# A change to a kernel

A Trainium2 kernel in Tile. Each change is traced through the code before it is run; then its result is given, and at the end why.

## The inputs

From the reference program:

~~~python
kernel_name = 'mk_sandwich_d1_jaxref_r8_52352d'
_drawn_inputs = setup_inputs
def setup_inputs(seed: int=0):
    np.random.seed(seed)
    _w = jnp.asarray
    def _L0_attn_setup():
        import jax, jax.numpy as jnp
        import numpy as np
        import math
        B, T, E = (2, 256, 256)
        G, QPG, D = (4, 4, 128)
        def sinusoidal_pe(t, d, dtype):
            pos = jnp.arange(t, dtype=jnp.float32)[:, None]
            i = jnp.arange(0, d, 2, dtype=jnp.float32)
            inv_freq = jnp.exp(-(jnp.log(10000.0) * i / d))
            ang = pos * inv_freq
            pe = jnp.zeros((t, d), dtype=jnp.float32)
            pe = pe.at[:, 0::2].set(jnp.sin(ang)).at[:, 1::2].set(jnp.cos(ang))
            return pe.astype(dtype)
        key = jax.random.key(seed)
        ks = jax.random.split(key, 6)
        s = lambda fan_in: 1.0 / math.sqrt(fan_in)
        return {'x': jax.random.normal(ks[0], (B, T, E), dtype=jnp.float32), 'wq': jax.random.uniform(ks[1], (E, G * QPG * D), jnp.float32, -s(E), s(E)), 'bq': jax.random.uniform(ks[2], (G * QPG * D,), jnp.float32, -s(E), s(E)), 'wkv': jax.random.uniform(ks[3], (E, 2 * G * D), jnp.float32, -s(E), s(E)), 'bkv': jax.random.uniform(ks[4], (2 * G * D,), jnp.float32, -s(E), s(E)), 'wo': jax.random.uniform(ks[5], (G * QPG * D, E), jnp.float32, -s(G * QPG * D), s(G * QPG * D))}
    _L0_attn_in = _L0_attn_setup()
    def _L0_ffn_setup():
        import jax, jax.numpy as jnp
        import numpy as np
        H = 256
        F = 176
        E = 64
        TOP_K = 6
        CAP = 64
        SCALE = 1.0
        F_SH = 2 * F
        B, S = (1, 256)
        key = jax.random.key(seed)
        ks = jax.random.split(key, 8)
        s = 0.02
        return {'hidden_states': jax.random.normal(ks[0], (B, S, H), jnp.float32), 'gate_w': jax.random.normal(ks[1], (E, H), jnp.float32) * s, 'w_gate': jax.random.normal(ks[2], (E, H, F), jnp.float32) * s, 'w_up': jax.random.normal(ks[3], (E, H, F), jnp.float32) * s, 'w_down': jax.random.normal(ks[4], (E, F, H), jnp.float32) * s, 'sh_gate': jax.random.normal(ks[5], (F_SH, H), jnp.float32) * s, 'sh_up': jax.random.normal(ks[6], (F_SH, H), jnp.float32) * s, 'sh_down': jax.random.normal(ks[7], (H, F_SH), jnp.float32) * s}
    _L0_ffn_in = _L0_ffn_setup()
    _d = {'L0_attn_x': _L0_attn_in['x'], 'L0_attn_wq': _L0_attn_in['wq'], 'L0_attn_bq': _L0_attn_in['bq'], 'L0_attn_wkv': _L0_attn_in['wkv'], 'L0_attn_bkv': _L0_attn_in['bkv'], 'L0_attn_wo': _L0_attn_in['wo'], 'L0_ffn_gate_w': _L0_ffn_in['gate_w'], 'L0_ffn_w_gate': _L0_ffn_in['w_gate'], 'L0_ffn_w_up': _L0_ffn_in['w_up'], 'L0_ffn_w_down': _L0_ffn_in['w_down'], 'L0_ffn_sh_gate': _L0_ffn_in['sh_gate'], 'L0_ffn_sh_up': _L0_ffn_in['sh_up'], 'L0_ffn_sh_down': _L0_ffn_in['sh_down']}
    _x0 = _d['L0_attn_x']
    _d['L0_attn_x'] = jax.random.normal(jax.random.fold_in(jax.random.key(seed), 1), (8, 512, 256), dtype=_x0.dtype)
    del _x0
    return _d
def setup_inputs(seed=0):
    import zlib
    import numpy as np
    out = dict(_drawn_inputs(seed))
    spreads = {}
    factors = {'L0_attn_bq': 2.822,
     'L0_ffn_gate_w': 3.506,
     'L0_ffn_w_gate': 2.861,
     'L0_ffn_w_up': 2.748,
     'L0_ffn_w_down': 2.758}
    for name, (base, spread) in spreads.items():
        noise = np.random.default_rng([zlib.crc32(name.encode()), seed]).standard_normal(out[name].shape)
        drawn = base * np.exp(spread * noise) if base else spread * noise
        out[name] = jnp.asarray(drawn.astype(out[name].dtype))
    for name, factor in factors.items():
        out[name] = (out[name] * factor).astype(out[name].dtype)
    return out
~~~

## The kernel

This version passes the check below. Parts that the changes do not touch are left out, as marked.

~~~python
import itertools
import math
from contextlib import ExitStack
import concourse.bass as bass
import concourse.tile as tile
from concourse import mybir
from concourse._compat import with_exitstack
from concourse.bass import ds, ts
from concourse.masks import make_identity
F32 = mybir.dt.float32
U32 = mybir.dt.uint32
I32 = mybir.dt.int32
# ... lines 13 to 16 left out
P = 128
B, T, E = 8, 512, 256
NT = B * T
NI = T // P
BS = 32
HALF = P // 2
NB = 5
NC = E // P
G, QPG, D = 4, 4, 128
NH = G * QPG
NX, F, TOPK, CAP = 64, 176, 6, 64
FC = F // 2
NM = NX // 2
FSH = 2 * F
SH_CHUNKS = [(0, 128), (128, 128), (256, 96)]
EPS = 1e-5
NEG = -3.0e38
BIG = 3.0e38
ROW = E + NX
WARM = 14
# ... lines 37 to 42 stand in the diff
    nc = tc.nc
    PSUM = bass.MemoryType.PSUM
    const = ctx.enter_context(tc.tile_pool(name="const", bufs=1))
# ... lines 46 to 52 stand in the diff
    x1_d = dram.tile([NT, E], F32, tag="x1_d", name="x1_d")
    xg_d = dram.tile([ET_ROWS + 1, ROW], F32, tag="xg_d", name="xg_d")
# ... lines 55 to 60 stand in the diff
    nc.gpsimd.memset(mhalf, -0.5)
    mhalf_abs = const.tile([P, NI], F32, tag="mhalf_abs", name="mhalf_abs")
    nc.gpsimd.memset(mhalf_abs, 0.5)
    def norm_scales(tiles, name):
        n = len(tiles)
        st = small.tile([P, n, 6], F32, tag="st", name=f"st_{name}")
        for i in range(n):
            nc.vector.bn_stats(st[:, i, :], tiles[i])
# ... lines 69 to 83 left out
        nc.scalar.activation(dst, src, AF.Identity, bias=shift[:, i : i + 1], scale=rs[:, i : i + 1])
# ... lines 85 to 114 left out
    with ExitStack() as part:
        def pool(name, bufs):
            return part.enter_context(tc.tile_pool(name=name, bufs=bufs))
        wpool = pool("weights", 1)
        p1 = pool("p1", 1)
        p2 = pool("p2", 2)
        p3 = pool("p3", 2)
        ET = mybir.EngineType
        order = ExitStack()
        order.enter_context(tc.manual_schedule(engines={ET.PE, ET.DVE, ET.Activation, ET.Pool, ET.SP}))
# ... lines 125 to 128 left out
        def load_x(b):
            t = p2.tile([P, NI, E], F32, tag="x", name=f"x_{b}")
            rows = x[ts(b, T), :].rearrange("(i p) e -> p i e", p=P)
# ... lines 132 to 145 left out
        bq_sb = load(bq_t, [D, NH], "bq_sb")
        pe_sb = load(pe_t, [D, T], "pe_sb")
        bv_sb = load(bv.rearrange("(g d) -> d g", d=D), [D, G], "bv_sb")
        wq_sb = [load(wq[:, ts(g, QPG * D)].rearrange("(c p) n -> p c n", p=P), [P, NC, QPG * D], f"wq_sb{g}")
# ... lines 150 to 152 left out
        for half, (t, w) in enumerate(((sg_sb, sh_gate_t), (su_sb, sh_up_t))):
# ... lines 154 to 157 left out
        for n, (f0, fw) in enumerate(SH_CHUNKS):
# ... lines 159 to 172 left out
        for half in range(2):
# ... lines 174 to 203 left out
        NK = B * NH
        seqs = {}
        live = {}
        po = {}
        def prepare(b):
            s = seqs[b] = {"kt": {}, "v": {}}
            def rows():
# ... lines 211 to 218 left out
            def turn():
                if 0 < b <= EARLY + 1:
                    blocks = p1.tile([P, NI, NC, NI, BS], F32, tag="y", name=f"xb_a{b}")
                    def rows():
                        s["rows"] = p1.tile([P, NI, NC, NI, BS], F32, tag="y", name=f"xr_a{b}")
                        return s["rows"]
                    exchange_rows(rows, s["xn"], blocks, exr_d[0])
                    return
                s["xnt"] = p2.tile([P, NC, T], F32, tag="xnt", name=f"xnt_{b}")
                transpose_rows(s["xnt"], s["xn"], f"a{b}")
            def sort():
                s["xnt"] = p2.tile([P, NC, T], F32, tag="xnt", name=f"xnt_{b}")
                for c in range(NC):
                    nc.gpsimd.tensor_copy(as_taken(s["xnt"][:, c, :], s["rows"]), in_order(s["rows"], c))
            yield rows
            yield scales
            yield normal
            yield turn
            if 0 < b <= EARLY + 1:
# ... lines 238 to 244 stand in the diff
            nc.vector.scalar_tensor_tensor(kt, pk, bk_sb[:, g : g + 1], pe_sb, ALU.add, ALU.add)
        def values(b, g, n):
# ... lines 247 to 253 stand in the diff
                                     start=c == 0, stop=c == NC - 1, skip_group_check=True)
            on_act(s["v"][g][:, ts(n, 2), :], pv)
        def group_step(k):
            b, n = divmod(k, NH)
            g, step = n // QPG + 1, n % QPG
            b, g = (b, g) if g < G else (b + 1, 0)
            if b == B:
# ... lines 261 to 265 left out
        def units_of(k):
            b, n = divmod(k, NH)
            g, m = divmod(n, NI)
# ... lines 269 to 271 left out
        halves = {}
        def queries(k):
            half, pair = divmod(k, 2)
            b, n = divmod(half, 2 * G)
            g, inner = divmod(n, 2)
# ... lines 277 to 283 stand in the diff
                                     rhs=seqs[b]["xnt"][:, c, :].rearrange("p (u v) -> p u v", v=P)[:, cols, :],
                                     start=c == 0, stop=c == NC - 1, skip_group_check=True)
            for n in range(2):
                h = 2 * pair + n
                nc.vector.scalar_tensor_tensor(
# ... lines 289 to 294 stand in the diff
            nc.gpsimd.memset(flat, 0.0)
            by_rows[k], first = [], 0
            for n, _ in units_of(k)[3]:
                w = key_blocks(n) * P
                by_rows[k].append(flat[:, first : first + 2 * w].rearrange("p (r c t) -> p r c t", r=2, t=BS))
                first += 2 * w
# ... lines 301 to 304 left out
        def blocks_of(k, q):
# ... lines 306 to 308 left out
            first = NI * (end - key_blocks(row // 2))
            return weighed[k % 2].rearrange("p j a r t -> p (j a) r t")[:, first : first + row + 1, r, :]
        def scores(k, q):
            b, g, m, _ = units_of(k)
            if k not in live:
                live[k] = {"least": small.tile([P, NI], F32, tag="least", name=f"least_{k}"),
                           "total": small.tile([P, NI], F32, tag="total", name=f"total_{k}")}
# ... lines 316 to 336 left out
        def placed(k):
            first = 0
            for n, end in units_of(k)[3]:
                count = key_blocks(n)
                yield n, end, first, count
                first += count
        def turned(k):
# ... lines 344 to 348 left out
            for h in range(QPG):
                nc.sync.dma_start(out=ex[:, h, :].rearrange("(a s) f -> s a f", s=BS),
                                  in_=eb[ts(h, BS)].rearrange("s a j r t -> s a (j r t)"))
            while readings:
                readings.pop()()
            l = live[k]
            l["et"] = p2.tile([P, QPG, NB, HALF], F32, tag="et", name=f"et_{k}")
            nc.sync.dma_start(out=l["et"].rearrange("s h j f -> s (h j f)"), in_=ex.rearrange("p h f -> p (h f)"))
            while next_rows:
                next_rows.pop()()
        def turned_at_once(k, evictions=(on_act, on_dve) * 2):
            l = live[k]
            et = l["et"] = p2.tile([P, QPG, NB, HALF], F32, tag="et", name=f"et_{k}")
            rows = et.rearrange("p h j (r t) -> p (j r) h t", t=BS)
            terms = [by_rows[k][u][:, r, ts(j, NI), :].rearrange("p c t -> p (c t)")
                     for u, (_, _, _, count) in enumerate(placed(k)) for j in range(count) for r in range(2)]
            for n in range(0, len(terms), NI):
                some = terms[n : n + NI]
                pt = ps_s.tile([P, NI, QPG, BS], F32, tag="s", name=f"pe_{k}_{n}")
                for at, e in enumerate(some):
                    nc.tensor.transpose(pt[:, at, :, :].rearrange("p h t -> p (h t)"), e, ident)
                evictions[n // NI](rows[:, n : n + len(some), :, :], pt[:, : len(some), :, :])
# ... lines 371 to 377 stand in the diff
                                     start=j == 0, stop=j == count - 1, skip_group_check=True)
            if k % 2 == 0:
                results[k // 2] = {i: p2.tile([D, QPG, P], F32, tag="ao", name=f"ao_{k}_{i}", bufs=3)
                                   for i in tiles_at(k // 2)}
            bias = bv_sb[:, g : g + 1]
            for n, _, _, _ in placed(k):
                ao = results[k // 2][n // 2][:, :, ts(n % 2, HALF)]
                if k == NK - 1 and n < NI:
                    nc.vector.tensor_scalar_add(ao, pav[:, :, n % 2, :], bias)
                else:
                    nc.scalar.activation(ao, pav[:, :, n % 2, :], AF.Identity, bias=bias)
# ... lines 389 to 391 left out
        def project(j, i):
            b, n = divmod(j, 2 * G)
            if n == 0 and i == 0:
                po[b] = [ps_o.tile([P, 2, E], F32, tag=f"o{n}", name=f"po_{b}_{n}") for n in range(2)]
            ao = results[j].pop(i)
# ... lines 397 to 399 left out
        def projections(k):
            j, odd = divmod(k, 2)
            j -= 2
            if j < 0:
                return
            if j % (2 * G) == 2 * G - 1:
                tiles = () if odd else tiles_at(j)
            else:
                tiles = tiles_at(j)[odd : odd + 1]
            for i in tiles:
                project(j, i)
        keyed = [None]
        def keys_at(b):
            return sorting[:, ts(b % 2, CAP + T // 2)]
        def best(dst, src):
            for r in range(0, CAP, 8):
                nc.vector.max(dst[:, r : r + 8], src)
                if r + 8 < CAP:
                    nc.vector.match_replace(out=src, in_to_replace=dst[:, r : r + 8], in_values=src,
                                            imm_value=0.0)
# ... lines 420 to 426 stand in the diff
            nc.vector.tensor_reduce(most, pg, AX.X, ALU.max, negate=True)
            sc = p1.tile([P, NI, NX], F32, tag="sc", name=f"sc_{b}")
            total = small.tile([P, NI], F32, tag="gtotal", name=f"gtotal_{b}")
            for i in range(NI):
                nc.scalar.activation(sc[:, i, :], pg[:, i, :], AF.Exp, bias=most[:, i : i + 1],
                                     accum_out=total[:, i : i + 1])
            yield
            recip = small.tile([P, NI], F32, tag="grecip", name=f"grecip_{b}")
            nc.vector.reciprocal(recip, total)
            top = small.tile([P, NI, 8], F32, tag="top", name=f"top_{b}")
            left = p1.tile([P, NI, NX], F32, tag="sc", name=f"left_{b}")
# ... lines 438 to 443 left out
            for i in range(NI):
                nc.vector.match_replace(out=left[:, i, :], in_to_replace=top[:, i, :],
                                        in_values=xg[:, i, E:ROW], imm_value=-2.0)
            chosen = p1.tile([P, NI, NX], BF16, tag="chosen", name=f"chosen_{b}")
# ... lines 448 to 454 stand in the diff
                        nc.tensor.matmul(pp[:, i, :], lhsT=w, rhs=chosen[:, j, :], start=n == 0,
                                         stop=n == len(terms) - 1)
                base = table["base"]
                at = table["places"] = p1.tile([P, NI, NX], F32, tag="sc", name=f"places_{b}")
                nc.vector.tensor_add(at, pp[:, :NI, :], base.unsqueeze(1).to_broadcast([P, NI, NX]))
                nc.vector.tensor_mul(at, at, chosen)
                if b + 1 < B:
                    table["base"] = p1.tile([P, NX], F32, tag="base", name=f"base_{b + 1}", bufs=2)
                    nc.vector.tensor_add(table["base"], base, pp[:, NI, :])
                nc.sync.dma_start(out=rows_of(lxg_d, b * T - ET_ROWS)[:, :, :ROW], in_=xg)
                nc.sync.dma_start(out=rows_of(lxg_d, b * T - ET_ROWS)[:, :, ROW:], in_=at)
                yield
# ... lines 467 to 473 stand in the diff
            if b == 0:
                keyed[0] = keys_at(0)
                nc.gpsimd.memset(keyed[0][:, :CAP], 0.0)
            now = keyed[0]
            nc.vector.scalar_tensor_tensor(now[:, CAP:], keyrow, float(-b * T), pc.rearrange("p j t -> p (j t)"),
                                           ALU.add, ALU.mult)
            keyed[0] = keys_at(b + 1)
# ... lines 481 to 487 stand in the diff
            nc.vector.tensor_copy(both[:, CAP:], pm)
            first = p1.tile([NX, CAP], F32, tag="first", name="first")
            yield
# ... lines 491 to 497 stand in the diff
            none = p1.tile([P, NM], F32, tag="none", name="none")
            nc.vector.tensor_scalar(none, pk, 0.0, own, ALU.is_equal, ALU.mult)
            row = p1.tile([P, NM], F32, tag="row", name="row")
            nc.vector.tensor_scalar(row, pk, 0.0, float(ET_ROWS - NT), ALU.is_equal, ALU.mult)
            nc.vector.tensor_sub(row, row, pk)
            idx = p1.tile([P, NM, 2], U32, tag="idx", name="idx")
            nc.vector.tensor_scalar_add(idx[:, :, 0], row, float(NT))
            nc.vector.scalar_tensor_tensor(idx[:, :, 1], row, offs, none, ALU.add, ALU.add)
            table["idx"], table["first"] = idx, first
        def free_slots():
            first, both = table["first"], p1.tile([NX, 2 * CAP], F32, tag="both", name="taken")
            nc.vector.tensor_scalar(both[:, :CAP], first, 0.0, None, ALU.is_gt)
            taken = p1.tile([NX, 1], F32, tag="taken", name="taken_sum")
            nc.vector.tensor_reduce(taken, both[:, :CAP], AX.X, ALU.add)
            nc.vector.tensor_scalar(both[:, CAP:], ident[:NX, :NX], taken, None, ALU.mult)
            onesf = p1.tile([NX, P], F32, tag="onesf", name="onesf")
            nc.vector.memset(onesf, 1.0)
# ... lines 515 to 521 stand in the diff
            nc.vector.tensor_copy(table["base"], pf[:, 0, :])
            any_ = p1.tile([1, NM], F32, tag="any", name="any")
            nc.vector.tensor_reduce(any_, pf[0:1, 1, :].rearrange("o (m k) -> o m k", k=2), AX.X, ALU.max)
            yield
            lst = p1.tile([1, 1 + NM], F32, tag="lst", name="lst")
            nc.vector.tensor_reduce(lst[:, 0:1], any_, AX.X, ALU.add)
            nc.vector.tensor_scalar(lst[:, 0:1], lst[:, 0:1], -1.0, 0.0, ALU.add, ALU.max)
            nc.vector.tensor_mul(any_, any_, turn)
            for r in range(0, NM, 8):
                nc.vector.max(lst[:, 1 + r : 9 + r], any_)
                if r + 8 < NM:
# ... lines 533 to 535 left out
            work = table["work"] = p1.tile([1, 1 + NM], I32, tag="work", name="work")
            nc.vector.tensor_copy(work[:, 0:1], lst[:, 0:1])
            nc.vector.tensor_scalar(lst[:, 1:], lst[:, 1:], -1.0, float(NM), ALU.mult, ALU.add)
            nc.vector.tensor_scalar_min(work[:, 1:], lst[:, 1:], float(NM - 1))
# ... lines 540 to 546 left out
        def load_gate_up(key):
            l, queue = pairs[key], nc.sync if key == "late" else nc.scalar
            m = l["m"]
            l["wgu"] = p3.tile([P, 2, 2, 2, F], F32, name=f"wgu_{key}", **l.get("wgu_at", {"tag": "wgu"}))
            for k, w in enumerate((w_gate, w_up)):
                queue.dma_start(out=l["wgu"][:, :, k, :, :].rearrange("p e c f -> p e (c f)"),
                                in_=w[ds(m * 2, 2)].rearrange("e (p c) f -> p e (c f)", p=P))
        def load_down(key):
            l, queue = pairs[key], nc.sync if key == "late" else nc.scalar
            m = l["m"]
            l["wd"] = p3.tile([FC, 2, 2, E], F32, name=f"wd_{key}", **l.get("wd_at", {"tag": "wd"}))
            queue.dma_start(out=l["wd"].rearrange("p e c h -> p e (c h)"),
                            in_=w_down[ds(m * 2, 2)].rearrange("e (p c) h -> p e (c h)", p=FC))
        def turn_rows(key):
            l = pairs[key]
            pt = ps_s.tile([P, 2, P], F32, tag="s", name=f"ptx_{key}")
            rows = l["gx"][:, :E].rearrange("s (p c) -> s c p", c=2)
            for c in range(2):
                nc.tensor.transpose(pt[:, c, :], rows[:, c, :], ident)
            l["gxt"] = p3.tile([P, 2, P], F32, tag="gxt", name=f"gxt_{key}")
            on_dve(l["gxt"], pt)
            l["gw"] = p3.tile([P, 2], F32, tag="gw", name=f"gw_{key}", bufs=4)
# ... lines 569 to 575 stand in the diff
                                     rhs=l["wgu"][:, e, :, c, :], start=c == 0, stop=c == 1)
            l["hid"] = p3.tile([P, F], F32, tag="xhid", name=f"hid_{key}")
            nc.scalar.activation(l["hid"], pgu[:, 0, :], AF.Tanh, scale=0.5)
            l["pgu"] = pgu
# ... lines 580 to 585 stand in the diff
            l = pairs[key]
            pt = ps_s.tile([P, 2, P], F32, tag="s", name=f"pth_{key}")
            cols = l["hid"].rearrange("s (p c) -> s c p", c=2)
            for c in range(2):
                nc.tensor.transpose(pt[:FC, c, :], cols[:, c, :], ident)
            l["ht"] = p3.tile([FC, 2, P], F32, tag="ht", name=f"ht_{key}")
# ... lines 592 to 598 stand in the diff
                                     rhs=l["wd"][:, e, c, :], start=c == 0, stop=c == 1)
            dd = l["dd"] = p3.tile([P, E], F32, tag="dd", name=f"dd_{key}", bufs=3)
            if key == "late":
                on_act(dd, pd)
                return
            for e in range(2):
                rows = slice(e * CAP, (e + 1) * CAP)
                nc.scalar.mul(dd[rows, :], pd[rows, :], l["gw"][rows, e : e + 1])
        def scatter(m):
            nc.gpsimd.indirect_dma_start(
                out=y_d[:, :], out_offset=bass.IndirectOffsetOnAxis(ap=table["idx"][:, m, 1:2], axis=0),
                in_=pairs.pop(m)["dd"], in_offset=None, compute_op=ALU.add)
        def marks(m, scores, places_, name, pool, tag):
            at = small.tile([P, 2, NI, 2], F32, tag="at", name=f"at_{name}")
            for n, t in enumerate((places_, scores)):
                nc.vector.tensor_copy(at[:, n, :, :], t[:, :, ds(m * 2, 2)])
            t = pool.tile([P, 2, NI, 2, CAP], F32, tag=tag, name=f"marks_{name}")
            shape = [P, NI, 2, CAP]
            nc.vector.tensor_tensor(t[:, 0], at[:, 0].unsqueeze(3).to_broadcast(shape),
# ... lines 618 to 620 left out
        def gather(key, parts):
# ... lines 622 to 627 left out
            gxt = pairs[key]["gxt"] = p3.tile([P, 2, P], F32, tag="gxt", name=f"gxt_{key}")
            on_dve(gxt, pt)
        def turn_scores(marked, name, pool, tag, bufs=None):
# ... lines 631 to 671 left out
        def finish(b, tags):
            ys = [q.tile([P, NI, E], F32, tag=tag, name=f"y{n}_{b}") for n, (q, tag) in enumerate(tags[:2])]
            for k in range(2):
                nc.scalar.dma_start(out=ys[k], in_=rows_of(y_d, k * (ET_ROWS + CAP) + b * T))
# ... lines 676 to 679 left out
                nc.gpsimd.tensor_add(ys[0][:, i, :], ys[0][:, i, :], ys[1][:, i, :])
            yield
            yield
            yield from output(b, ys[0], x1)
        def residual(b, q, tag):
# ... lines 685 to 693 stand in the diff
                    nc.tensor.matmul(py[i // 2][:, i % 2, :], lhsT=hid[:fw, n, ts(i, P)], rhs=sd_sb[:fw, n, :],
                                     start=n == 2 and i % 2 == 0, stop=False, skip_group_check=True)
            def late(py):
                l["y"] = p1.tile([P, NI, E], F32, tag="y", name=f"y_{b}")
                for i in range(NI):
                    nc.tensor.matmul(py[i // 2][:, i % 2, :], lhsT=l["gt"][:, ts(i, P)], rhs=l["dd"], start=False,
                                     stop=True, skip_group_check=True)
                    if i % 2:
                        on_act(l["y"][:, i - 1 : i + 1, :], py[i // 2])
                nc.sync.dma_start(out=rows_of(ly_d, b * T - ET_ROWS), in_=l["y"])
# ... lines 704 to 713 stand in the diff
                    pgu.append(pp)
                if fw < P:
                    l["lg"] = p1.tile([NX, T], F32, tag="y", name=f"lg_{b}")
                    on_act(l["lg"][: NX // 2, :], pgu[0][fw:, :])
                    on_act(l["lg"][NX // 2 :, :], pgu[1][fw:, :])
# ... lines 719 to 725 stand in the diff
                yield
                if b != B - 2 or n == 2:
                    todo.pop(n)()
                    yield
            if b >= B - 2:
                return
            def products(i, py, first, last):
                for n, (f0, fw) in enumerate(SH_CHUNKS):
                    nc.tensor.matmul(py, lhsT=hid[:fw, n, ts(i, P)], rhs=sd_sb[:fw, n, :], start=first and n == 0,
# ... lines 735 to 741 stand in the diff
                    if b >= EARLY:
                        nc.tensor.matmul(py[:, k, :], lhsT=l["gt"][:, ts(i, P)], rhs=l["dd"], start=False, stop=True,
                                         skip_group_check=True)
                on_act(y[:, ts(n, 2), :], py)
            yield
            nc.sync.dma_start(out=rows_of(y_d, b * T) if b < EARLY else rows_of(ly_d, b * T - ET_ROWS), in_=y)
            yield
        def feed_forward(b):
            xt, sums = seqs[b]["x"], po.pop(b)
# ... lines 751 to 757 left out
            def residual_sums():
                mv, rs = l.pop("scales")
                shift = shifts(mv, rs, f"o{b}") if b < EARLY else None
# ... lines 761 to 767 left out
            def store():
                (nc.scalar if b < EARLY else nc.sync).dma_start(out=rows_of(x1_d, b * T), in_=xt)
            def rows():
                mv, rs = l.pop("scales")
                l["xg"] = p1.tile([P, NI, ROW], F32, tag="xg", name=f"xg_{b}")
                shift = shifts(mv, rs, f"f{b}") if b < EARLY else None
                for i in range(NI):
                    if b < EARLY and i % 2:
# ... lines 776 to 778 left out
            def turn():
                if b < EARLY - 1:
                    l["xt2"] = p1.tile([P, NI, NC, NI, BS], F32, tag="xt2", name=f"xt2_{b}")
                    blocks = p1.tile([P, NI, NC, NI, BS], F32, tag="xn", name=f"xb_f{b}")
                    exchange_rows(lambda: l["xt2"], l["xg"], blocks, exr_d[1])
                    return
                l["xt2"] = p1.tile([P, NC, T], F32, tag="xt2", name=f"xt2_{b}")
                transpose_rows(l["xt2"], l["xg"], f"f{b}")
            def gate():
# ... lines 788 to 794 stand in the diff
            steps = {
                "2D": copies, "3M": lambda: scales(l["o"], "o"), "4A": residual_sums,
                "5M": lambda: scales(xt, "f"), "5B": store, "6A": rows,
                "6M": turn, "7A": shared_gate, "7B": go("f"), "8A": gate,
                "8D": go("r"), "9D": go("r"),
            }
            if b < B - 2:
                steps |= {"9A": go("f"), "9B": go("f"), "11A": go("f"), "11B": go("f")}
            if b < EARLY:
                steps |= {"10A": go("r"), "10D": go("r", 2),
                          "11D": go("r", 2), "12A": go("f"), "12D": go("r", 2), "13A": go("f"), "13D": go("r", 2)}
                if b == EARLY - 1:
                    steps["6D"] = steps.pop("6M")
                    return steps
                steps["7M"], steps["7D"] = steps.pop("7A"), steps.pop("7B")
                expert, choose = steps["9A"], steps.pop("8D")
# ... lines 811 to 835 left out
        def last_part(before, spare):
# ... lines 837 to 844 left out
            xt2 = p2.tile([P, NC, T], F32, tag="rows", name=f"xt2_{b}")
# ... lines 846 to 885 left out
            py = l["py"] = [ps_o.tile([P, 2, E], F32, tag=f"o{n}", name=f"py_{b}_{n}") for n in range(2)]
# ... lines 887 to 896 left out
                nc.tensor.matmul(py[i // 2][:, i % 2, :], lhsT=gt[:, ts(i, P)], rhs=pairs["late"]["dd"],
                                 start=False, stop=True, skip_group_check=True)
# ... lines 899 to 915 left out
            y = p2.tile([P, NI, E], F32, tag="xnt", name=f"y_{b}")
# ... lines 917 to 926 left out
        EARLY_TAGS = [(p3, "wgu"), (p3, "wd")]
        def finish_early():
            rows = [finish(b, EARLY_TAGS + [[(p1, "xn"), (p2, "xnt")][b % 2]]) for b in range(EARLY)]
# ... lines 930 to 947 left out
        def side(s, place):
            behind.pop(f"{s}{place}", lambda: None)()
# ... lines 950 to 952 left out
        for k in range(NK):
            b, s = divmod(k, NH)
            active = k >= EARLY * NH + 14
            if k == NK - 5:
                rows_at(NK - 2)
                rows_at(NK - 1)
            scores(k, 3)
            scores(k, 2)
            if s == 6 and b <= EARLY:
                ahead = prepare(b + 1)
                next_rows.append(next(ahead))
            if 0 <= k - 1 < NK - 2:
                turned(k - 1)
            if twice and not finishing:
# ... lines 967 to 972 stand in the diff
            weigh(k)
# ... lines 974 to 999 stand in the diff
                table["m"] = nc.values_load(work[0:1, 1:2], (ET.DVE, ET.SP), min_val=0, max_val=NM - 1)
                pairs["late"] = {"m": table["m"], "wgu_at": {"tag": "wgu_late", "bufs": 1},
                                 "wd_at": {"tag": "wd_late", "bufs": 1}}
                load_gate_up("late")
            if k == FIRST_FREE + 2:
                load_down("late")
            if s == 2 and b:
                behind = feed_forward(b - 1)
            side(s, "D")
            if s == 6 and b == EARLY + 1:
                ahead = prepare(b + 1)
            if s in ((6, 8, 9) if b == EARLY + 1 else (10,) if b <= EARLY else ()):
                next(ahead)()
            group_step(k)
            twice = active and k > EARLY * NH + NH
            if twice and not finishing:
                next(routed, None)
            if finishing and k < NK - 1:
                next(routed, None)
# ... lines 1019 to 1029 left out
        with tc.For_i(0, table["rest"], 1) as n:
# ... lines 1031 to 1033 left out
            load_down("late")
            parts, gts = [], []
            for b in range(EARLY, B):
                q, tag = [(p1, "hid"), (wpool, "e0"), (wpool, "e1")][b - EARLY]
                xg = q.tile([P, NI, LROW], F32, tag=tag, name=f"rest_xg_{b}")
                nc.sync.dma_start(out=xg, in_=rows_of(lxg_d, b * T - ET_ROWS))
                q, tag = [(p1, "y"), (p2, "x"), (p1, "xt2")][b - EARLY]
                mark, marked = marks(m, xg[:, :, E:ROW], xg[:, :, ROW:], f"rest_{b}", q, tag)
                parts.append((xg, mark))
                gts.append(turn_scores(marked, f"rest_{b}", p2, *(("kt",) if b > EARLY else ("gt", 1))))
            gather("late", parts)
            gate_up("late")
            gate_up_hidden("late")
            turn_hidden("late")
            down("late")
            for i in range(NI):
                nc.tensor.matmul(sums[i // 2][:, i % 2, :], lhsT=gts[-1][:, ts(i, P)], rhs=pairs["late"]["dd"],
                                 start=False, stop=True, skip_group_check=True)
            for b in range(EARLY, B - 1):
# ... lines 1053 to 1059 stand in the diff
                for _ in output(b, y, residual(b, p1, "xn")):
                    pass
        with tc.manual_schedule(engines={ET.PE, ET.DVE, ET.Activation, ET.Pool, ET.SP}):
            last_output(sums, *last)
def _positions():
    import numpy as np
    f = np.float32
    inv = np.exp(-(np.log(f(10000.0)) * np.arange(0, D, 2, dtype=f) / f(D))).astype(f)
    ang = np.arange(T, dtype=f)[:, None] * inv
    pe = np.zeros((T, D), f)
    pe[:, 0::2], pe[:, 1::2] = np.sin(ang), np.cos(ang)
    return pe.T
def kernel(**inputs):
# ... lines 1073 to 1076 left out
    bkv = a["L0_attn_bkv"].reshape(G, 2, D)
# ... lines 1078 to 1105 left out
~~~

## The check

Each version is built for the chip and then run in the instruction-level simulator with its race detector on. The run must end, and the outputs must be finite and agree with the reference within bounds. A version can fail by a data race, a semaphore race, a deadlock, NaN or inf, wrong values, a read of memory that it has not written, or a refusal by the build. The simulator fills memory that was never written with NaN and refuses most reads of bytes that still belong to an earlier tile. Tile gives a tile its slot at its first write; tiles of one tag take their slots in the order in which the code first writes them, while other ready work may be reordered; a deadlock over slots is found when the kernel is built.

## Change 1, to the kernel above

~~~diff
--- before.py
+++ after.py
@@ -37,6 +37,8 @@
 EARLY = 5
 ET_ROWS = EARLY * T
 LROW = ROW + NX
+TH = T // 2
+JOINED_FROM, JOINED_TO = 2, (EARLY + 1) * G
 @with_exitstack
 def sandwich_kernel(ctx, tc, x, wq, bq_t, wkv, bk_t, bv, wo, gate_wt, w_gate, w_up, w_down,
                     sh_gate_t, sh_up_t, sh_down_t, pe_t, out):
@@ -46,7 +48,8 @@
     dram = ctx.enter_context(tc.tile_pool(name="dram", bufs=1, space=bass.MemoryType.DRAM))
     small = ctx.enter_context(tc.tile_pool(name="small", bufs=4))
     ps_s = ctx.enter_context(tc.tile_pool(name="ps_s", bufs=3, space=PSUM))
-    ps_m = ctx.enter_context(tc.tile_pool(name="ps_m", bufs=3, space=PSUM))
+    ps_m = ctx.enter_context(tc.tile_pool(name="ps_m", bufs=2, space=PSUM))
+    ps_b = ctx.enter_context(tc.tile_pool(name="ps_b", bufs=1, space=PSUM))
     ps_o = ctx.enter_context(tc.tile_pool(name="ps_o", bufs=1, space=PSUM))
     ex_d = [dram.tile([P, QPG, NB * HALF], F32, tag=f"ex{n}_d", name=f"ex{n}_d") for n in range(2)]
     exr_d = [dram.tile([P, NI, NC * NI * BS], F32, tag=f"exr{n}_d", name=f"exr{n}_d") for n in range(2)]
@@ -55,6 +58,14 @@
     y_d = dram.tile([2 * (ET_ROWS + CAP), E], F32, tag="y_d", name="y_d")
     lxg_d = dram.tile([NT - ET_ROWS, LROW], F32, tag="lxg_d", name="lxg_d")
     ly_d = dram.tile([NT - ET_ROWS, E], F32, tag="ly_d", name="ly_d")
+    banks = {"late": False, "kept": 0, "since": 0}
+    def bank(shape, name, kept=False):
+        banks["since"] += 1
+        if banks["late"] and not kept and banks["since"] > 2 - banks["kept"]:
+            banks["since"] = 0
+            return ps_b.tile(shape, F32, tag="b", name=name)
+        banks["kept"] += kept
+        return ps_m.tile(shape, F32, tag="m", name=name)
     ident = const.tile([P, P], F32, tag="ident", name="ident")
     make_identity(nc, ident)
     mhalf = const.tile([P, NI], F32, tag="mhalf", name="mhalf")
@@ -238,7 +249,7 @@
                 yield sort
         def keys(b, g):
             s = seqs[b]
-            pk = ps_m.tile([P, T], F32, tag="m", name=f"pk_{b}_{g}")
+            pk = bank([P, T], f"pk_{b}_{g}")
             for c in range(NC):
                 nc.tensor.matmul(pk, lhsT=wkv_sb[:, c, g, 0, :], rhs=s["xnt"][:, c, :], start=c == 0, stop=c == NC - 1)
             kt = s["kt"][g] = p2.tile([D, T], F32, tag="kt", name=f"kt_{b}_{g}")
@@ -247,7 +258,7 @@
             s = seqs[b]
             if n == 0:
                 s["v"][g] = p2.tile([P, NI, D], F32, tag="v", name=f"v_{b}_{g}")
-            pv = ps_m.tile([P, 2, D], F32, tag="m", name=f"pv_{b}_{g}_{n}")
+            pv = bank([P, 2, D], f"pv_{b}_{g}_{n}")
             for i in range(2):
                 for c in range(NC):
                     nc.tensor.matmul(pv[:, i, :], lhsT=s["xnt"][:, c, ts(2 * n + i, P)], rhs=wkv_sb[:, c, g, 1, :],
@@ -277,7 +288,7 @@
             cols = slice(1, 3) if inner else slice(0, NI, 3)
             if not pair:
                 halves[half] = p2.tile([D, 2 * NI, QPG, BS], F32, tag="qt", name=f"qt_{half}")
-            pq = ps_m.tile([P, 2, 2, P], F32, tag="m", name=f"pq_{k}")
+            pq = bank([P, 2, 2, P], f"pq_{k}")
             for n in range(2):
                 for c in range(NC):
                     nc.tensor.matmul(pq[:, n, :, :], lhsT=wq_sb[g][:, c, ts(2 * pair + n, D)],
@@ -289,6 +300,82 @@
                     halves[half][:, :, h, :].rearrange("d (u r) t -> d u r t", u=2),
                     pq[:, n, :, :].rearrange("d u (r t) -> d u r t", t=BS), bq_sb[:, g * QPG + h : g * QPG + h + 1],
                     pe_sb.rearrange("d (u r t) -> d u r t", u=NI, t=BS)[:, cols, :, :], ALU.add, ALU.add)
+        joined = {}
+        def join_heads(g):
+            t = p3.tile([P, 4, 2, D], F32, tag="wgu" if g >= 2 else "wd", name=f"heads_{g}")
+            w = wq_sb[g].rearrange("p c (n k d) -> p c k n d", k=2, d=D)
+            nc.gpsimd.tensor_add(t[:, 0], w[:, 0, 1], w[:, 1, 1])
+            nc.gpsimd.tensor_sub(t[:, 1], t[:, 0], w[:, 0, 0])
+            nc.gpsimd.tensor_sub(t[:, 2], w[:, 0, 0], w[:, 0, 1])
+            nc.gpsimd.tensor_sub(t[:, 3], w[:, 1, 0], t[:, 1])
+            joined[g] = t
+        def sides_of(t, c):
+            tiles = t[:, c, :].rearrange("p (u v) -> p u v", v=P)
+            return tiles[:, 1:3, :], tiles[:, 0:NI:3, :]
+        def join_rows(b):
+            (x11, x12), (x21, x22) = [sides_of(seqs[b]["xnt"], c) for c in range(NC)]
+            if "rows" not in joined:
+                joined["rows"] = p3.tile([P, 4, 2, P], F32, tag="wd_late", name="rows_joined", bufs=1)
+            t = joined["rows"]
+            nc.gpsimd.tensor_sub(t[:, 0], x12, x11)
+            nc.gpsimd.tensor_sub(t[:, 1], x22, t[:, 0])
+            nc.gpsimd.tensor_sub(t[:, 2], x22, x12)
+            nc.gpsimd.tensor_sub(t[:, 3], x21, t[:, 1])
+        asked = {}
+        def in_pairs(k):
+            return k % 2 == 0 and JOINED_FROM <= k // QPG + 1 < JOINED_TO
+        def product(out, factor, first=False, last=False):
+            nc.tensor.matmul(out, lhsT=factor[0], rhs=factor[1], start=first, stop=last, skip_group_check=True)
+        def ask(k):
+            group, pair = k // QPG + 1, k % QPG // 2
+            b, g = divmod(group, G)
+            if pair == 0:
+                for half in (2 * group, 2 * group + 1):
+                    halves[half] = p2.tile([D, 2 * NI, QPG, BS], F32, tag="qt" if group % 2 else "rows",
+                                           name=f"qt_{half}")
+            (x11, x12), (x21, x22) = [sides_of(seqs[b]["xnt"], c) for c in range(NC)]
+            w, t, j = wq_sb[g].rearrange("p c (n k d) -> p c k n d", k=2, d=D), joined["rows"], joined[g]
+            f = {1: (w[:, 0, 0, pair], x11), 2: (w[:, 1, 0, pair], x21), 3: (j[:, 3, pair], x22),
+                 4: (w[:, 1, 1, pair], t[:, 3]), 5: (j[:, 0, pair], t[:, 0]), 6: (j[:, 1, pair], t[:, 1]),
+                 7: (j[:, 2, pair], t[:, 2])}
+            l = asked[k] = {"f": f, "out": [[halves[2 * group + 1 - u][:, :, 2 * pair + n, :] for u in range(2)]
+                                            for n in range(2)],
+                            "bias": [bq_sb[:, g * QPG + 2 * pair + n : g * QPG + 2 * pair + n + 1] for n in range(2)]}
+            front = bank([P, 2, 2, P], f"pq_front_{k}")
+            l["back"] = back = ps_b.tile([P, 2, 2, P], F32, tag="b", name=f"pq_back_{k}")
+            product(front[:, 0], f[1], first=True)
+            product(front[:, 1], f[2], last=True)
+            product(back[:, 0], f[6], first=True)
+            product(back[:, 1], f[7])
+            l["r"] = r = [p3.tile([D, 2, P], F32, tag=tag, name=f"{tag}_{k}") for tag in ("gxt", "ht")]
+            tiles = pe_sb.rearrange("d (u v) -> d u v", v=P)
+            nc.vector.tensor_add(r[0], front[:, 0], tiles[:, 1:3, :])
+            nc.vector.tensor_add(r[1], front[:, 0], tiles[:, 0:NI:3, :])
+            total(l, 0, 0, front[:, 1])
+        def total(l, n, u, bank_):
+            def blocks(t):
+                return t.rearrange("d u (r t) -> d (u r) t", t=BS)
+            nc.vector.scalar_tensor_tensor(l["out"][n][u], blocks(bank_), l["bias"][n], blocks(l["r"][u]),
+                                           ALU.add, ALU.add)
+        def ask_sum(k):
+            l = asked[k]
+            nc.vector.tensor_add(l["r"][0], l["back"][:, 0], l["r"][0])
+        def answer(k):
+            l = asked[k]
+            product(l["back"][:, 0], l["f"][5])
+            nc.vector.tensor_add(l["r"][1], l["back"][:, 0], l["r"][1])
+            total(l, 1, 1, l["back"][:, 1])
+        def ask_rest(k):
+            l = asked[k]
+            third = ps_s.tile([P, 2, P], F32, tag="s", name=f"third_{k}")
+            product(third, l["f"][3], first=True, last=True)
+            total(l, 0, 1, third)
+        def ask_fourth(k):
+            l = asked[k]
+            product(l["back"][:, 1], l["f"][4], last=True)
+        def answer_fourth(k):
+            l = asked.pop(k)
+            total(l, 1, 0, l["back"][:, 1])
         by_rows = {}
         def rows_at(k):
             flat = p2.tile([P, NB * 2 * P], F32, tag="rows", name=f"by_rows_{k}")
@@ -371,7 +458,7 @@
         def mix(k):
             b, g, m, _ = units_of(k)
             et = live.pop(k)["et"]
-            pav = ps_m.tile([P, QPG, 2, HALF], F32, tag="m", name=f"pav_{k}")
+            pav = bank([P, QPG, 2, HALF], f"pav_{k}")
             for n, _, first, count in placed(k):
                 for j in range(count):
                     nc.tensor.matmul(pav[:, :, n % 2, :], lhsT=seqs[b]["v"][g][:, j, :], rhs=et[:, :, first + j, :],
@@ -420,7 +507,7 @@
                 yield
         def route(b, xg, l):
             lg = l.pop("lg")
-            pg = ps_m.tile([P, NI, NX], F32, tag="m", name=f"pg_{b}")
+            pg = bank([P, NI, NX], f"pg_{b}")
             for i in range(NI):
                 nc.tensor.transpose(pg[:, i, :], lg[:, ts(i, P)], ident[:NX, :NX])
             most = small.tile([P, NI], F32, tag="most", name=f"most_{b}")
@@ -448,7 +535,7 @@
             nc.vector.tensor_scalar(chosen, left, 0.0, None, ALU.is_lt)
             if b >= EARLY:
                 yield
-                pp = ps_m.tile([P, NI + 1, NX], F32, tag="m", name=f"pp_{b}")
+                pp = bank([P, NI + 1, NX], f"pp_{b}")
                 for i in range(NI + 1):
                     terms = [(ones, j) for j in range(i)] + [(upto, i)] * (i < NI)
                     for n, (w, j) in enumerate(terms):
@@ -467,7 +554,7 @@
                 return
             nc.sync.dma_start(out=rows_of(xg_d, b * T), in_=xg[:, :, :ROW])
             yield
-            pc = ps_m.tile([P, 2, P], F32, tag="m", name=f"pc_{b}")
+            pc = bank([P, 2, P], f"pc_{b}")
             for j in range(NI):
                 nc.tensor.matmul(pc[ts(j // 2, NX), j % 2, :], lhsT=chosen[:, j, :], rhs=identb,
                                  start=True, stop=True)
@@ -481,7 +568,7 @@
             yield
             yield from best(keyed[0][:, :CAP], now)
         def tables():
-            pm = ps_m.tile([NX, CAP], F32, tag="m", name="pm")
+            pm = bank([NX, CAP], "pm")
             nc.tensor.matmul(pm, lhsT=ident[:, NX:], rhs=keyed[0][:, :CAP], start=True, stop=True)
             both = p1.tile([NX, 2 * CAP], F32, tag="both", name="both")
             nc.vector.tensor_copy(both[:, :CAP], keyed[0][:NX, :CAP])
@@ -491,7 +578,7 @@
             for n, _ in enumerate(best(first, both)):
                 if n % 2:
                     yield
-            pk = ps_m.tile([P, NM], F32, tag="m", name="pslot")
+            pk = bank([P, NM], "pslot")
             cols = ident[:NX, :NX].rearrange("p (m k) -> p k m", k=2)
             for odd in range(2):
                 nc.tensor.matmul(pk[ts(odd, CAP), :], lhsT=first, rhs=cols[:, odd, :], start=True, stop=True)
@@ -515,7 +602,7 @@
             room = p1.tile([NX, 1], F32, tag="room", name="room")
             nc.vector.tensor_scalar(room, first[:, CAP - 1 :], 0.0, None, ALU.is_equal)
             yield
-            pf = ps_m.tile([P, 2, NX], F32, tag="m", name="pfree")
+            pf = bank([P, 2, NX], "pfree")
             nc.tensor.matmul(pf[:, 0, :], lhsT=onesf, rhs=both[:, CAP:], start=True, stop=True)
             nc.tensor.matmul(pf[0:1, 1, :], lhsT=room, rhs=ident[:NX, :NX], start=True, stop=True)
             table["base"] = p1.tile([P, NX], F32, tag="base", name=f"base_{EARLY}", bufs=2)
@@ -569,7 +656,7 @@
             nc.vector.tensor_copy(l["gw"], l["gx"][:, E + 2 * key : E + 2 * key + 2])
         def gate_up(key):
             l = pairs[key]
-            pgu = ps_m.tile([P, 2, F], F32, tag="m", name=f"pgu_{key}")
+            pgu = bank([P, 2, F], f"pgu_{key}", True)
             for c in range(2):
                 for e in range(2):
                     nc.tensor.matmul(pgu[ts(e, CAP)], lhsT=l["gxt"][:, c, ts(e, CAP)],
@@ -580,6 +667,7 @@
         def gate_up_hidden(key):
             l = pairs[key]
             pgu = l.pop("pgu")
+            banks["kept"] -= 1
             nc.vector.scalar_tensor_tensor(l["hid"], l["hid"], 1.0, pgu[:, 0, :], ALU.add, ALU.mult)
             nc.vector.scalar_tensor_tensor(l["hid"], l["hid"], 0.5, pgu[:, 1, :], ALU.mult, ALU.mult)
         def turn_hidden(key):
@@ -592,7 +680,7 @@
             on_dve(l["ht"], pt[:FC])
         def down(key):
             l = pairs[key]
-            pd = ps_m.tile([P, E], F32, tag="m", name=f"pd_{key}")
+            pd = bank([P, E], f"pd_{key}")
             for c in range(2):
                 for e in range(2):
                     nc.tensor.matmul(pd[ts(e, CAP), :], lhsT=l["ht"][:, c, ts(e, CAP)],
@@ -685,9 +773,9 @@
             x1 = q.tile([P, NI, E], F32, tag=tag, name=f"x1_{b}")
             nc.sync.dma_start(out=x1, in_=rows_of(x1_d, b * T))
             return x1
-        def shared(b, xt2, l, banks="mmmmmm"):
+        def shared(b, xt2, l, tags="mmmmmm"):
             hid = p1.tile([P, len(SH_CHUNKS), T], F32, tag="hid", name=f"hid_{b}")
-            banks, todo = iter(banks), {}
+            tags, todo = iter(tags), {}
             def part(py, n):
                 fw = SH_CHUNKS[n][1]
                 for i in range(NI):
@@ -704,10 +792,12 @@
             l |= {"late": late, "part": part, "hidden": lambda n: todo.pop(n)()}
             for n, (f0, fw) in reversed(list(enumerate(SH_CHUNKS))):
                 mw = min(P, fw + NX // 2)
-                pgu = []
+                pgu, kept = [], 0
                 for w_sb, name in ((sg_sb, "psg"), (su_sb, "psu")):
-                    tag = next(banks)
-                    pp = {"m": ps_m, "s": ps_s}[tag].tile([P, T], F32, tag=tag, name=f"{name}_{b}_{n}")
+                    tag = next(tags)
+                    kept += tag == "m"
+                    pp = (bank([P, T], f"{name}_{b}_{n}", True) if tag == "m" else
+                          ps_s.tile([P, T], F32, tag=tag, name=f"{name}_{b}_{n}"))
                     for c in range(NC):
                         nc.tensor.matmul(as_taken(pp[:mw, :], xt2), lhsT=w_sb[:, c, ds(f0, mw)], rhs=in_order(xt2, c),
                                          start=c == 0, stop=c == NC - 1)
@@ -719,7 +809,8 @@
                 gs = (p2.tile([P, T], F32, tag="qt", name=f"gs_{b}_{n}") if b == B - 2 and n == 0 else
                       p2.tile([P, T], F32, tag="gs", name=f"gs_{b}_{n}", bufs=1))
                 nc.scalar.activation(gs[:fw, :], pgu[0][:fw, :], AF.Tanh, scale=0.5)
-                def hidden(n=n, fw=fw, gs=gs, pgu=pgu):
+                def hidden(n=n, fw=fw, gs=gs, pgu=pgu, kept=kept):
+                    banks["kept"] -= kept
                     nc.vector.scalar_tensor_tensor(gs[:fw, :], gs[:fw, :], 1.0, pgu[0][:fw, :], ALU.add, ALU.mult)
                     nc.vector.scalar_tensor_tensor(hid[:fw, n, :], gs[:fw, :], 0.5, pgu[1][:fw, :], ALU.mult, ALU.mult)
                 todo[n] = hidden
@@ -735,7 +826,7 @@
                                      stop=last and n == len(SH_CHUNKS) - 1, skip_group_check=True)
             y = l["y"] = p1.tile([P, NI, E], F32, tag="y", name=f"y_{b}")
             for n in range(2):
-                py = ps_m.tile([P, 2, E], F32, tag="m", name=f"py_{b}_{n}")
+                py = bank([P, 2, E], f"py_{b}_{n}")
                 for k in range(2):
                     i = 2 * n + k
                     products(i, py[:, k, :], k == 0, b < EARLY)
@@ -788,7 +879,7 @@
                 l["r"] = route(b, l["xg"], l)
                 next(l["r"])
             def shared_gate():
-                l["f"] = shared(b, l["xt2"], l, "mmmmss" if b == B - 2 else "mmmmmm")
+                l["f"] = shared(b, l["xt2"], l, "mmmmss" if b == B - 2 else "msmsms" if b < EARLY else "mmmmmm")
                 next(l["f"])
             def go(which, n=1):
                 return lambda: [next(l[which]) for _ in range(n)]
@@ -967,6 +1058,15 @@
                 next(routed, None)
             scores(k, 1)
             scores(k, 0)
+            if in_pairs(k - 1):
+                answer(k - 1)
+            if in_pairs(k - 2):
+                answer_fourth(k - 2)
+                banks["late"] = k // QPG + 1 == JOINED_TO
+            quiet = in_pairs(k) and not (1 <= b < EARLY and s in (10, 12))
+            if quiet:
+                projections(k)
+                ask(k)
             if k == NK - 1:
                 projections(k)
                 turned_at_once(k - 1, (on_dve,) * NI)
@@ -974,26 +1074,38 @@
             if b <= EARLY and s == 8:
                 next(ahead)()
             side(s, "A")
-            if k < NK - 1:
+            if k < NK - 1 and not quiet:
                 projections(k)
             side(s, "B")
             if active and not finishing:
                 next(routed, None)
             if s == 9 and b <= EARLY + 1:
                 next(ahead)()
-            if k + 2 < NK:
+            if k + 2 < JOINED_FROM * QPG or JOINED_TO * QPG <= k + 2 < NK:
                 queries(k + 2)
+            if in_pairs(k):
+                if not quiet:
+                    ask(k)
+                ask_sum(k)
+            if in_pairs(k - 1):
+                ask_rest(k - 1)
             if finishing:
                 next(routed, None)
             side(s, "M")
             if k >= 2:
                 mix(k - 2)
+            if in_pairs(k - 1):
+                ask_fourth(k - 1)
             if b <= EARLY and s == 8:
                 next(ahead)()
             if active and not finishing:
                 next(routed, None)
             for _ in range((1, 1, 1, 1, 1, 1, 0, 0, 0, 0, 0, 0, 2, 2, 2, 2, 2, 2, 2, 1, 1, 1, 1)[k] if k < NH + 7 else 0):
                 next(zeroing, None)
+            if k in (0, 4, 7, 10):
+                join_heads({0: 2, 4: 3, 7: 0, 10: 1}[k])
+            if k == 0 or s == 11 and b < EARLY:
+                join_rows(b + 1 if k else 0)
             if k == FIRST_FREE:
                 work = table["work"]
                 table["rest"] = nc.values_load(work[0:1, 0:1], min_val=0, max_val=NM - 1)
@@ -1053,7 +1165,7 @@
                 y = p2.tile([P, NI, E], F32, tag="xnt", name=f"rest_y_{b}")
                 nc.sync.dma_start(out=y, in_=rows_of(ly_d, b * T - ET_ROWS))
                 for i in range(NI):
-                    py = ps_m.tile([P, E], F32, tag="m", name=f"rest_py_{b}_{i}")
+                    py = bank([P, E], f"rest_py_{b}_{i}")
                     nc.tensor.matmul(py, lhsT=gts[b - EARLY][:, ts(i, P)], rhs=pairs["late"]["dd"], start=True, stop=True)
                     nc.vector.tensor_add(y[:, i, :], y[:, i, :], py)
                 nc.sync.dma_start(out=rows_of(ly_d, b * T - ET_ROWS), in_=y)
~~~

### Trace

**1. Hunks in order.**
- Constants: `TH` (unused), `JOINED_FROM, JOINED_TO = 2, 24`.
- Pools: `ps_m` goes from 3 to 2 slots; new `ps_b` has 1 slot, tag "b".
- `bank()`: picks "m" or "b" from the counters `late`, `kept`, `since`.
- `keys`, `values`, `queries`: `pk`, `pv`, `pq` come from `bank()`.
- New `join_heads` (p3 "wgu"/"wd"), `join_rows` (p3 "wd_late", bufs 1), and `ask` through `answer_fourth` (`front` in "m", `back` in "b", `third` in "s", `r` in "gxt"/"ht", `halves` in "qt"/"rows").
- `mix`, `route`, `tables`, `free_slots`, `down`, `py`, `rest_py`: `bank()`.
- `gate_up` and `shared`: kept banks, with `kept` lowered in the hidden step.
- `shared_gate`: "msmsms" for `b < EARLY`.
- Main loop: new calls, `projections` moved on quiet steps, `queries` restricted, `join_*` scheduled.

**2. PSUM count.** 3 (s) + 2 (m) + 1 (b) + 2 (o0, o1) = 8 banks, as before. `front` and `back` are 2·2·128·4 = 2048 B, one bank each. The budget fits.

**3. Algebra.** Let A11=`w[:,0,0]`, A21=`w[:,0,1]`, A12=`w[:,1,0]`, A22=`w[:,1,1]`, and B=x.
- `join_heads`: t0=A21+A22=S1, t1=S1−A11=S2, t2=A11−A21=S3, t3=A12−S2=S4.
- `join_rows`: T1=B12−B11, T2=B22−T1, T3=B22−B12, t3=B21−T2=−T4.
- Products: f1=P1, f2=P2, f3=P3, f4=−P4, f5=P5, f6=P6, f7=P7.
- out(0,0)=P2+P1+pe, which is C11.
- After `ask_sum`, r0=P1+P6+pe. After f5, `back[:,0]`=P6+P5, so r1=P1+P6+P5+pe.
- out(1,1)=r1+P7, which is C22. out(0,1)=r1+P3, which is C12. out(1,0)=r0+P7−P4, which is C21.

All four Winograd outputs are correct.

**4. Head and column mapping.** With "(n k d)", the column is n·256+k·128+d, so head = 2·pair+k. That matches `2 * pair + n` in `out` and `bias`. Column set u=0 is tiles 1:3 and goes to `halves[2*group+1]`. The old `queries` sends `inner`=1 (`slice(1, 3)`) to the odd half, so the mapping agrees.

**5. Written-bits in `back`.** The Trainium skill, PSUM page, states that a first matmul clears the bits of the whole bank, and that later ones overwrite where the bit is clear and add where it is set. f6 starts and clears; f7 overwrites its half; f5 adds onto P6; f4 adds onto P7. `front` follows the same pattern: f1 starts and f2 overwrites. No other tile shares either bank. The page allows a synchronised read of a partial sum in mid-group. The VectorE reads precede f5 and f4 in code order, so Tile tracks them as write-after-read.

**6. Operands.** The GpSimd ops touch only SBUF. Each VectorE op has one PSUM tensor input, and its scalar `bias` is in SBUF. Each matmul has 256 output columns, below the 512 limit. The GpSimd chains t0→t1→t3 read the same partitions they wrote, and they are tracked.

**7. Coverage of `halves`.** `in_pairs` holds for even k with k//4 in 1..22, so k = 4..90, groups 2..23.
- `queries(k+2)` runs for indices below 8 (halves 0–3) and from 96 (halves 48 up). The asks fill halves 4–47.
- For group 2, `ask` runs at k=4 and 6. The last write, `answer_fourth(6)`, comes at k=8 after the scores of step 8.
- That late write is out(1,0), the odd half. In the old code the odd half was finished at step 9 (`queries(11)`), so its reader is at step 10 or later.
- The even half finishes in `ask_rest(6)` at k=7, before step 8.

The body of `scores` is left out, but the old timing bounds these reads.

**8. First writes of the joined tiles.**
- `joined[2]` is written at k=0 and read at 4; `joined[3]` at 4 and 8; `joined[0]` at 7 and 12; `joined[1]` at 10 and 16.
- `join_rows(b+1)` runs at s=11. Before it, prepare gives `rows` at s=6, two steps at s=8, `turn` at s=9 and `sort` at s=10, so `xnt` exists.
- The last old-batch ask is at s=10, and its `ask_fourth` at s=11 stands above `join_rows`. The read therefore precedes the rewrite, and the new batch first asks at s=12.

**9. The single "b" slot.** `back_k` is first written in `ask(k)` and last read in `answer_fourth(k)` at k+2, which precedes `ask(k+2)` in code. `late` becomes true when k//4+1 == 24 in a step where `in_pairs(k-2)` holds, which is k=92, just after the last `back` read. `bank()` never hands out "b" earlier, so nothing collides with `back`.

**10. Two "m" slots before k=92.** With "msmsms", one "m" bank and one "s" bank stay held across a `yield`. All other `bank()` tiles are read inside the function that writes them, including `front`, so one free slot lets them pass in turn. The routed `gate_up` starts at `active`, k ≥ 94, after `late`. `feed_forward(4)` runs in steps 82–95; `feed_forward(5)` starts at 98.

**11. "m" slots after k=92.** With `kept`=2 the test is `since > 0`, so every unkept tile goes to "b". The risk is a third kept tile. "mmmmmm" keeps two per chunk. For b=6, "mmmmss" holds chunk 2 until its `hidden`, then chunk 1 (two "m"), with chunk 0 in "s". A `pgu` of `gate_up` held at the same time would need a third "m" slot and deadlock under the manual order. The old code needed a free slot for transient tiles among its three, which limits held tiles to two whenever one passes. The routed generator is left out.

**12. p3 tags.** "wgu" holds heads 2 until k=87 and heads 3 until `ask_rest` at k=91; "wd" holds heads 0 until k=79 and heads 1 until k=83. A `wgu` load written before k=87 or a `wd` load written before k=79, and needed before then, would cycle. Routed steps begin at 94. `wd_late` is read last at k=75 (group 23 uses it through k=91). That count is corrected: `join_rows(5)` at k=75 is the last write, and the last read is `ask_fourth(90)` at k=91. `load_down("late")` runs at `FIRST_FREE + 2`. `FIRST_FREE` is left out, but its step reads `table["work"]`, which follows `tables` after `route(4)`. Sizes: a heads tile is 4096 B, against 5632 B for `wgu` and 4096 B for `wd`; the joined rows are 4096 B, equal to `wd_late`. `r` is 1024 B, equal to `gxt`. SBUF does not grow here.

**13. Tags "qt" and "rows".** A half is 8·4·32·4 = 4096 B, below the 5120 B of `by_rows`.
- Odd groups use both "qt" slots and even groups both "rows" slots. Group 3 asks at k=8, after group 1's scores at steps 4–7.
- Group 2 asks at k=4 into "rows". Whether early `rows_at` tiles still hold those slots is left out; the printed calls are at NK−5.
- Group 23 holds "qt" until step 95. `queries(96)` at k=94 needs a slot, and half 46 was read at steps 92–93, so one is free. Half 49 is written at step 96, after half 47 is done.

**14. Weighing.** The algebra, written-bits, first writes and bank count all close on printed lines, and fp32 Winograd adds only small rounding. The open risk is a slot deadlock on the two "m" slots or on the borrowed tags, which depends on omitted schedule lines. The riskiest new access is the rewrite of `joined["rows"]`, closed by `ask_fourth(k - 1)` standing above `join_rows`. The forecast is a pass.

Verdict before the run: it passes the check (chance of passing: 62 in 100).

### Result

The version passed the check. It also gave the right result on a Trainium2 chip.

## Why change 1 passed

A near version deadlocked:

~~~text
DeadlockException: Deadlock detected!
Tile pgu_18_8925 (needed by I-8926, InstMatmult from kernel.py::660) is waiting for a slot of tag 'b' of pool 'ps_b' (bufs=1); all of that tag's slots are held by pgu_late_8900.
If the tiles on a line above must be live at the same time, raise bufs= for their tag or give some of them another tag.
  line 1209, in kernel: with tile.TileContext(nc) as tc:
~~~

From that version to this one (the hunks that bear on the fault; 3 others are left out):

~~~diff
--- before.py
+++ after.py
@@ -59,9 +59,11 @@
     lxg_d = dram.tile([NT - ET_ROWS, LROW], F32, tag="lxg_d", name="lxg_d")
     ly_d = dram.tile([NT - ET_ROWS, E], F32, tag="ly_d", name="ly_d")
-    banks = {"late": False, "count": 0}
-    def bank(shape, name):
-        banks["count"] += 1
-        if banks["late"] and banks["count"] % 3 == 0:
+    banks = {"late": False, "kept": 0, "since": 0}
+    def bank(shape, name, kept=False):
+        banks["since"] += 1
+        if banks["late"] and not kept and banks["since"] > 2 - banks["kept"]:
+            banks["since"] = 0
             return ps_b.tile(shape, F32, tag="b", name=name)
+        banks["kept"] += kept
         return ps_m.tile(shape, F32, tag="m", name=name)
     ident = const.tile([P, P], F32, tag="ident", name="ident")
@@ -655,5 +657,5 @@
         def gate_up(key):
             l = pairs[key]
-            pgu = bank([P, 2, F], f"pgu_{key}")
+            pgu = bank([P, 2, F], f"pgu_{key}", True)
             for c in range(2):
                 for e in range(2):
@@ -666,4 +668,5 @@
             l = pairs[key]
             pgu = l.pop("pgu")
+            banks["kept"] -= 1
             nc.vector.scalar_tensor_tensor(l["hid"], l["hid"], 1.0, pgu[:, 0, :], ALU.add, ALU.mult)
             nc.vector.scalar_tensor_tensor(l["hid"], l["hid"], 0.5, pgu[:, 1, :], ALU.mult, ALU.mult)
~~~

The change cuts `ps_m` to two slots and adds a one-slot pool, `ps_b`. The easiest place to break is that slot once `banks["late"]` is true. The deciding rule comes from the message: tiles that must be live together need more `bufs` or different tags.

`pgu` is written in `gate_up`, but its last read is in `gate_up_hidden`, a later call. Once `late` was true, the near version sent every third tile to "b" by `banks["count"] % 3 == 0`, whatever its lifetime. `pgu_late_8900` took the slot and `pgu_18_8925` drew "b" as well. The deadlock implies that the read freeing `pgu_late` waits on the matmul I-8926, likely through the manual order; the lines that order these calls are left out. The build found the cycle, so that version gave no program.

This version passes `True` in `bank([P, 2, F], f"pgu_{key}", True)`, and `not kept` bars such tiles from "b". The two `pgu` tiles can then take the two "m" slots. With `kept` at 2, the test `banks["since"] > 2 - banks["kept"]` is `since > 0`, so every unkept tile goes to "b" and none waits on a held slot. `banks["kept"] -= 1` in `gate_up_hidden` restores the rotation.

The trace in hindsight. Steps 3, 5, 8 and 9 decided it; their algebra and counts hold on recount. Step 10 gives steps 82–95 for `feed_forward(4)`, but its last printed step, "13D", falls at k=93; the slip changes nothing. Another false phrase, in step 12: "`wd_late` is read last at k=75". The last read is at k=91, as that step then corrected.

Step 11 worked out the `kept`=2 case but never named `not kept` as the guard on "b". Step 14 ranked the `joined["rows"]` rewrite riskiest, while the near version failed on the "b" slot.

Steps 7, 11, 12 and 13 rested on left-out lines: `scores`, the routed generator, `FIRST_FREE`, and the readers of the halves. The pass settles the open doubts: no slot cycle arises on "m" or on the borrowed "wgu", "wd", "wd_late", "qt" and "rows" tags.

To carry over. When a PSUM pool is split and a helper assigns tiles to tags by a counter, list the tiles whose last read comes in a later call than their write. Check that none can land in a one-slot tag if another tile of that tag is first written before its last read, and that the number held at once fits the slots of their own tag.
